# A change to a kernel

A Trainium2 kernel in raw Bass. Each change is traced through the code before it is run; then its result is given, and at the end why.

## The inputs

From the reference program:

~~~python
kernel_name = 'mk_adaln_d2_jaxref_r8_4ce3cd'
~~~

The reference program's inputs, by name, type and shape:

~~~text
L0_attn_x: float32 [1, 2048, 256]
L0_attn_slope_rate: float32 [16, 1, 1]
L0_attn_W_qkvu: float32 [1024, 256]
L0_attn_W_out: float32 [256, 256]
L0_ffn_w_gate_router: float32 [8, 256]
L0_ffn_w_gate_proj: float32 [8, 96, 256]
L0_ffn_w_up_proj: float32 [8, 96, 256]
L0_ffn_w_down_proj: float32 [8, 256, 96]
L0_c: float32 [1, 256]
L0_wmod: float32 [256, 1536]
L1_attn_W_K: float32 [16, 128, 256]
L1_attn_W_Q: float32 [16, 128, 256]
L1_attn_W_V: float32 [16, 128, 256]
L1_attn_W_O: float32 [256, 2048]
L1_ffn_gate_w: float32 [8, 256]
L1_ffn_base_gate_up: float32 [256, 1408]
L1_ffn_base_down: float32 [704, 256]
L1_ffn_expert_gate_up: float32 [8, 256, 1408]
L1_ffn_expert_down: float32 [8, 704, 256]
L1_c: float32 [1, 256]
L1_wmod: float32 [256, 1536]
~~~

## The kernel

This version passes the check below. Parts that the changes do not touch are left out, as marked.

~~~python
from contextlib import ExitStack
import concourse.bass as bass
from concourse import mybir
F32 = mybir.dt.float32
F32R = mybir.dt.float32r
I32 = mybir.dt.int32
ALU = mybir.AluOpType
ACT = mybir.ActivationFunctionType
AX = mybir.AxisListType
P = 128
LN_EPS = 1e-5
RMS_EPS = 1e-6
LEAST_GATE = 0.25
MASKED = -1e10
LOWEST = -3.0e38
class Turn:
    def __init__(self):
        self.fixed, self.round = 0, None
    def at(self):
        return self.fixed if self.round is None else self.fixed + self.round
    def next(self):
        at = self.at()
        self.fixed += 1
        return at
    def enter(self, i, per):
        self.round, self.start, self.per = i * per, self.fixed, per
    def leave(self, rounds):
        assert self.fixed == self.start + self.per, (self.fixed, self.start, self.per)
        self.fixed, self.round = self.start + self.per * rounds, None
def wait(eng, sem, value):
    if isinstance(value, int) and value <= 0:
        return
    eng.wait_ge(sem, value)
def two_blocks(nc, x_in, slope, w_qk, w_kvu, w_out0, router0, gu0, down0, c0, wmod0,
               w_k, w_q, w_v, w_o, router1, gu1, down1, c1, wmod1, out, stop=9):
    S, D = x_in.shape
    NT = S // P
    KB = D // P
    CH = 512
    NC_ = S // CH
    TC = CH // P
    H0 = slope.shape[0]
    D0 = D // H0
    STRIP = 32
    HG = P // STRIP
    G0 = H0 // HG
    H1, _, DH = w_k.shape
    E = router0.shape[1]
    ctx = ExitStack()
    with ctx:
        def sem(name):
            return ctx.enter_context(nc.semaphore(name))
        def sb(name, shape, dt=F32, where=ctx):
            return where.enter_context(nc.sbuf_tensor(name, shape, dt))
        bank = [ctx.enter_context(nc.psum_tensor(f"bank{n}", [P, 512], F32)) for n in range(8)]
        WORK, SIDE = 4, 4
# ... lines 57 to 61 left out
        spare = sb("spare", [P, 1])
# ... lines 63 to 72 left out
        def norm_buffers(where, tag):
            return (sb(f"xhat{tag}", [P, 2 * TC, D], where=where), sb(f"hf{tag}", [P, 4, CH], where=where))
        st = ExitStack()
# ... lines 76 to 124 left out
        st = ExitStack()
        F_L = [down0.shape[1], down1.shape[1]]
        FT = -(-F_L[1] // P)
        FMAX = F_L[1]
# ... lines 129 to 134 left out
        HID = 8
# ... lines 136 to 151 left out
        st = ExitStack()
# ... lines 153 to 156 left out
        V_hi = sb("V_hi", [P, NT, 2 * DH], F32R, where=st)
        V_lo = sb("V_lo", [P, NT, 2 * DH], F32R, where=st)
        SLOT = 4
        def row_width(q, r):
            return (q * TC + r + 1) * P
        def row_start(q, r):
            return sum(row_width(NC_ - 2 + q % 2, a) + SLOT for a in range(r))
        prob = [sb(f"prob{n}", [P, row_start(n, TC)], where=st) for n in range(2)]
        PTR = 4
        pT_hi = sb("pT_hi", [P, PTR, CH], F32R, where=st)
        pT_lo = sb("pT_lo", [P, PTR, CH], F32R, where=st)
        zT_hi = sb("zT_hi", [P, CH], F32R, where=st)
        zT_lo = sb("zT_lo", [P, CH], F32R, where=st)
        wkq = sb("wkq", [P, KB, 4 * DH], where=st)
        wkq_hi = sb("wkq_hi", [P, KB, 4 * DH], F32R, where=st)
        wkq_lo = sb("wkq_lo", [P, KB, 4 * DH], F32R, where=st)
        wv = sb("wv", [P, KB, 2 * DH], where=st)
        wv_hi = sb("wv_hi", [P, KB, 2 * DH], F32R, where=st)
        wv_lo = sb("wv_lo", [P, KB, 2 * DH], F32R, where=st)
# ... lines 176 to 199 left out
        x_done = [sem(f"x_done{n}") for n in range(4)]
# ... lines 201 to 229 left out
        s_split = sem("s_split")
        s_neg = sem("s_neg")
        s_full = sem("s_full")
        s_free = sem("s_free")
# ... lines 234 to 240 left out
        s_zhi = sem("s_zhi")
        s_zlo = sem("s_zlo")
        s_inv = sem("s_inv")
        stored = sem("stored")
        block = ctx.enter_context(nc.Block())
        def mo(n):
            return ((xhat, hf), (xhat_m, hf_m), (xhat_s, hf_s), (xhat_m, hf_m))[n]
        XD = [1 + NT * a for a in (1, gu0.shape[0], H1, gu1.shape[0])]
        A_EXPS = H0 + G0 + 2
        A_BASE = 2 * 2 + NC_ * KB
        A_WORK = 2 * G0 + 6 * TC
        S_RING = 3
        HEAD_WORK = 2 * NC_ + TC * sum(range(1, NC_ + 1)) + NT // 2
        PAIR_WORK = NT // 2 + 2 * HEAD_WORK
        PAIR_SPLIT, PAIR_LOADS = 10, 7 * 16
        HEAD_PT = sum(TC * (q + 1) for q in range(NC_))
        Z_BANK = 7
        ORDER = [[("K", 0, 0)], [("Q", 0, 0)], [("Q", 0, 1)],
                 [("V", 0, 0), ("S", 0, 0)], [("Q", 0, 2)],
                 [("T", 0, 0), ("S", 0, 1)], [("Q", 0, 3)], [("O", 0, 0)],
                 [("T", 0, 1), ("S", 0, 2)], [("Q", 1, 0)], [("O", 0, 1)],
                 [("T", 0, 2), ("S", 0, 3)], [("K", 1, 0)], [("Q", 1, 1)], [("O", 0, 2)],
                 [("T", 0, 3), ("S", 1, 0)], [("Q", 1, 2)], [("O", 0, 3)],
                 [("T", 1, 0), ("S", 1, 1)], [("Q", 1, 3)], [("O", 1, 0)],
                 [("T", 1, 1), ("S", 1, 2)], [("O", 1, 1)],
                 [("T", 1, 2), ("S", 1, 3)], [("O", 1, 2)], [("T", 1, 3)], [("O", 1, 3)]]
        IN_ORDER = [step for line in ORDER for step in line]
        AHEAD = 3
        def parts_of(what, q):
            return {"T": TC * (q + 1), "S": TC * (q + 1), "V": NT // 2}.get(what, 1)
        def take(steps, line):
            runs = [(steps[what](j, q), parts_of(what, q)) for what, j, q in line]
            most = max(n for _, n in runs)
            for p in range(most):
                for run, n in runs:
                    for _ in range((p + 1) * n // most - p * n // most):
                        next(run)
            for run, _ in runs:
                for _ in run:
                    pass
        ROWS_BY = {}
        for what, j, q in IN_ORDER:
            if what == "S":
                ROWS_BY[j, q] = TC * (len(ROWS_BY) + 1)
        def work_of(what, q):
            return {"K": NC_, "Q": 1, "V": NT // 2, "S": TC * (q + 1), "T": 0, "O": TC // 2}[what]
        def work_behind(n):
            return sum(work_of(what, q) for what, _, q in IN_ORDER[:n])
        assert work_behind(len(IN_ORDER)) == PAIR_WORK and PAIR_WORK % S_RING == 0 and 2 * HEAD_PT % 4 == 0
        m_tiles = [[(f * P, min(P, F - f * P)) for f in range(-(-F // P))] for F in F_L]
        m_count = [gu0.shape[0], gu1.shape[0]]
        m_base = [A_BASE + NC_ * A_WORK + NC_ * KB]
        m_base.append(m_base[0] + m_count[0] * 2 * len(m_tiles[0]) * NC_ + 2 * NC_ * KB)
        @block.sync
        def _(sp):
# ... lines 296 to 311 left out
            def load_expert(n, e, before, before_dn):
                gu, dn, F = (gu0, gu1)[n], (down0, down1)[n], F_L[n]
                wait(sp, m_raw[n], before)
                sp.dma_start(mgu[:, :, 0:2 * F], gu[bass.ds(e, 1), :, :].rearrange("a (k p) f -> p (a k) f", p=P)).then_inc(m_gu[n], 16)
                wait(sp, m_raw[n], before_dn)
                full = F // P
                if full:
                    sp.dma_start(mdn[:, 0:full, :], dn[bass.ds(e, 1), 0:full * P, :].rearrange("a (f p) d -> p (a f) d", p=P)).then_inc(m_dn[n], 16)
                sp.dma_start(mdn[0:F - full * P, full, :], dn[bass.ds(e, 1), full * P:F, :].rearrange("a p d -> (a p) d")).then_inc(m_dn[n], 16)
            def mixture(n):
                router = (router0, router1)[n]
                sp.wait_ge(x_done[2 * n], XD[2 * n])
                sp.dma_start(rt[:, :, :], router.rearrange("(k p) e -> p k e", p=P)).then_inc(m_rt[n], 16)
                load_expert(n, 0, 0, 0)
                rounds = (m_count[n] - 1) // 2
                with sp.Fori(0, rounds) as i:
                    for half in range(2):
                        load_expert(n, 2 * i + half + 1, i * 10 + 5 * half + 2, i * 10 + 5 * half + 5)
                if m_count[n] - 2 * rounds == 2:
                    load_expert(n, m_count[n] - 1, 10 * rounds + 2, 10 * rounds + 5)
            if stop >= 1:
                mixture(0)
            if stop >= 2:
                sp.wait_ge(x_done[1], XD[1])
                def load_pair(i):
                    for j in range(2):
                        for a, w in enumerate((w_k, w_q)):
                            sp.dma_start(wkq[:, :, (2 * j + a) * DH:(2 * j + a + 1) * DH],
                                         w[bass.ds(2 * i + j, 1), :, :].rearrange("a (k p) h -> p (a k) h", p=P)).then_inc(s_w, 16)
                        sp.dma_start(wv[:, :, j * DH:(j + 1) * DH],
                                     w_v[bass.ds(2 * i + j, 1), :, :].rearrange("a (k p) h -> p (a k) h", p=P)).then_inc(s_w, 16)
                    sp.dma_start(wo[:, :, :], w_o[bass.ds(2 * i, 2), :, :].rearrange("a p d -> p a d")).then_inc(s_w, 16)
                load_pair(0)
                with sp.Fori(0, H1 // 2 - 1) as i:
                    sp.wait_ge(s_split, i * PAIR_SPLIT + PAIR_SPLIT)
                    load_pair(i + 1)
            if stop >= 3:
# ... lines 349 to 356 left out
        def _(pool):
            def rounded(out_, in_):
                ones_ = one[:, :].rearrange("p (a b) -> p a b", a=1).to_broadcast(list(in_.shape))
                return pool.tensor_tensor(out_, in_, ones_, ALU.mult)
# ... lines 361 to 413 left out
            def split_expert(n, half, at, loads):
# ... lines 415 to 419 left out
                pool.tensor_tensor(gu_lo[half][:, :, 0:2 * F], mgu[:, :, 0:2 * F],
                                   gu_hi[half][:, :, 0:2 * F].bitcast(F32), ALU.subtract).then_inc(m_raw[n], 1)
                pool.wait_ge(m_dn[n], loads * 16 * dmas)
                pool.wait_ge(m_raw[n], at + 2)
# ... lines 424 to 428 left out
                pool.tensor_tensor(dn_lo[half][:, 0:nt, :], mdn[:, 0:nt, :],
                                   dn_hi[half][:, 0:nt, :].bitcast(F32), ALU.subtract).then_inc(m_raw[n], 1)
            def mixture(n):
                pool.wait_ge(x_done[2 * n], XD[2 * n])
                F, tiles = F_L[n], m_tiles[n]
                last = len(tiles) - 1
# ... lines 435 to 446 left out
                T = m_count[n]
# ... lines 448 to 460 left out
            if stop >= 2:
                pool.wait_ge(x_done[1], XD[1])
                pool.memset(negmask[:, :], 0.0).then_inc(s_neg, 1)
                pool.wait_ge(s_neg, 1)
# ... lines 465 to 467 left out
                def split_pair(pair, used):
                    at = pair * PAIR_SPLIT
                    pool.wait_ge(s_w, pair * PAIR_LOADS + PAIR_LOADS)
                    def split(hi, lo, raw, step):
                        rounded(hi, raw).then_inc(s_split, 1)
                        pool.wait_ge(s_split, at + step + 1)
                        pool.tensor_tensor(lo, raw, hi.bitcast(F32), ALU.subtract).then_inc(s_split, 1)
                    used(after["S", 0, 0])
                    split(wv_hi[:, :, :], wv_lo[:, :, :], wv[:, :, :], 0)
                    for j in range(2):
                        used(after["Q", j, NC_ - 1])
                        c = slice(2 * j * DH, (2 * j + 2) * DH)
                        split(wkq_hi[:, :, c], wkq_lo[:, :, c], wkq[:, :, c], 2 + 2 * j)
                    for j in range(2):
                        pool.tensor_tensor(wo[:, j, :], wo[:, j, :], gates[1][:, 0, :], ALU.mult).then_inc(s_split, 1)
                    pool.wait_ge(s_split, at + 8)
                    used(PAIR_WORK)
                    split(wo_hi[:, :, :], wo_lo[:, :, :], wo[:, :, :], 8)
                split_pair(0, lambda work: None)
                with pool.Fori(0, H1 // 2 - 1) as i:
                    split_pair(i + 1, lambda work: pool.wait_ge(s_full, i * PAIR_WORK + work))
            if stop >= 3:
                mixture(1)
        @block.vector
        def _(dve):
            work = Turn()
            for n in range(2):
# ... lines 495 to 510 left out
                dve.tensor_scalar(gsgn[:, :, :], g, 0.0, 2.0, ALU.is_ge, ALU.mult).then_inc(mod_step, 1)
                dve.scalar_tensor_tensor(gabs[:, :, :], g, -1.0, g, ALU.mult, ALU.max).then_inc(mod_step, 1)
                dve.wait_ge(mod_step, 5 * n + 3)
                dve.tensor_scalar(gabs[:, :, :], gabs[:, :, :], LEAST_GATE, None, ALU.max).then_inc(mod_step, 1)
                dve.wait_ge(mod_step, 5 * n + 4)
                dve.scalar_tensor_tensor(g, gsgn[:, :, :], -1.0, gabs[:, :, :], ALU.add, ALU.mult).then_inc(mod_step, 1)
            def norm(n):
                xh, hfb = mo(n)
                layer, v = n // 2, 2 * (n % 2)
                if n:
                    dve.wait_ge(x_done[n - 1], XD[n - 1])
                for t in range(NT):
                    if n == 0 and t % TC == 0:
                        dve.wait_ge(x_loaded[t // TC], 16)
                    dve.bn_stats(stats[:, t, :], x[:, t, :]).then_inc(n_step[n], 1)
                dve.wait_ge(n_step[n], NT)
                dve.tensor_tensor(msum[:, :], stats[:, :, 1], stats[:, :, 4], ALU.add).then_inc(n_step[n], 1)
                dve.tensor_tensor(mdif[:, :], stats[:, :, 1], stats[:, :, 4], ALU.subtract).then_inc(n_step[n], 1)
                dve.tensor_tensor(vsum[:, :], stats[:, :, 2], stats[:, :, 5], ALU.add).then_inc(n_step[n], 1)
                dve.wait_ge(n_step[n], NT + 3)
                dve.tensor_tensor(mdif[:, :], mdif[:, :], mdif[:, :], ALU.mult).then_inc(n_step[n], 1)
                dve.tensor_scalar(msum[:, :], msum[:, :], 0.5, None, ALU.mult).then_inc(n_step[n], 1)
                dve.wait_ge(n_step[n], NT + 4)
                dve.scalar_tensor_tensor(vsum[:, :], mdif[:, :], D / 4, vsum[:, :], ALU.mult, ALU.add).then_inc(n_step[n], 1)
                dve.wait_ge(n_std[n], 1)
                dve.reciprocal(rstd[:, :], rstd[:, :]).then_inc(n_step[n], 1)
                dve.wait_ge(n_step[n], NT + 7)
                first = work.at()
                lo_of = lambda u: (h_lo[:, u % KB, u // KB * CH:(u // KB + 1) * CH], h_hi[:, u % KB, u // KB * CH:(u // KB + 1) * CH])
                def lo_part(u):
                    lo, hi = lo_of(u)
                    dve.wait_ge(n_hi[n], u + 1)
                    dve.tensor_tensor(lo, hfb[:, u % 4, :], hi.bitcast(F32), ALU.subtract).then_inc(n_lo[n], 1)
                def turned(c):
                    for k in range(KB):
                        u, at = c * KB + k, work.next()
                        dve.wait_ge(work_full, at + 1)
                        dve.tensor_scalar(hfb[:, u % 4, :], bank[at % WORK][:, :], cols[layer][:, v + 1, k:k + 1],
                                          cols[layer][:, v, k:k + 1], ALU.mult, ALU.add).then_inc(work_free, 1)
                        if u >= 1:
                            lo_part(u - 1)
                for c in range(NC_):
                    if c >= 2:
                        dve.wait_ge(work_full, first + KB * (c - 1))
                    for t in range(c * TC, (c + 1) * TC):
                        dve.tensor_scalar(xh[:, t % (2 * TC), :], x[:, t, :], msum[:, t:t + 1], rstd[:, t:t + 1],
                                          ALU.subtract, ALU.mult).then_inc(n_xhat[n], 1)
                    if c >= 1:
                        turned(c - 1)
                turned(NC_ - 1)
                lo_part(NC_ * KB - 1)
            def tables():
                dve.wait_ge(consts, 8)
                dve.tensor_copy(lag[:, :], lag_i[:, :]).then_inc(a_tab, 1)
                dve.tensor_copy(rowf[:, :], rowi[:, :]).then_inc(a_tab, 1)
                dve.tensor_copy(endf[:, :], endi[:, :]).then_inc(a_tab, 1)
                dve.wait_ge(a_loaded[3], 16)
                dve.tensor_scalar(nslope[:, :], nslope[:, :], -1.0, None, ALU.mult).then_inc(a_tab, 1)
                dve.wait_ge(a_loaded[4], 16 * HG)
                dve.tensor_scalar(nslope_s[:, :], nslope_s[:, :], -1.0, None, ALU.mult).then_inc(a_tab, 1)
                dve.wait_ge(a_tab, 5)
                dve.tensor_scalar(lag[:, :], lag[:, :], 0.0, None, ALU.max).then_inc(a_tab, 1)
# ... lines 573 to 585 left out
                    def by_token(t):
                        at = work.next()
                        dve.wait_ge(a_ks, token(t) + 1)
                        dve.tensor_tensor(kd[:, t % 2, :, 0:D0], ksil[:, t % 2, :].rearrange("p (h d) -> p h d", d=D0),
                                          kdec[:, :].rearrange("p (h a) -> p h a", a=1).to_broadcast([P, H0, D0]), ALU.mult).then_inc(a_kd, 1)
                        dve.tensor_copy(vt[:, t % 2, :], bank[(work.fixed - 1) % WORK][:, D:2 * D]).then_inc(work_free, 1)
                        work.next()
                        dve.wait_ge(work_full, at + 2)
                        dve.tensor_copy(ut[:, t % 2, :], bank[(work.fixed - 1) % WORK][:, 0:D]).then_inc(work_free, 1)
                    def out_lo(t):
                        at = work.next()
                        dve.wait_ge(a_ohi, token(t) + 1)
                        dve.tensor_tensor(oT_lo[:, t, :], bank[(work.fixed - 1) % WORK][:, 0:D], oT_hi[:, t, :].bitcast(F32),
                                          ALU.subtract).then_inc(work_free, 1)
# ... lines 600 to 641 left out
                def done(ins):
                    step[0] += 1
                    ins.then_inc(m_top[n], 1)
                    dve.wait_ge(m_top[n], step[0])
# ... lines 646 to 672 left out
                        def lo_part():
                            u = lo.next()
                            w = tiles[f_of[0]][1]
                            f_of[0] += 1
                            dve.wait_ge(m_hi[n], u + 1)
                            s = (lo.fixed - 1) % HID
                            dve.tensor_tensor(hid_lo[0:w, s, :], hid[0:w, (lo.fixed - 1) % 2, :], hid_hi[0:w, s, :].bitcast(F32),
                                              ALU.subtract).then_inc(m_lo[n], 1)
# ... lines 681 to 717 left out
            def softmax_attention():
# ... lines 719 to 722 left out
                exps = Turn()
                dve.memset(rinv[:, :, :], 0.0).then_inc(s_free, S_RING)
                dve.memset(spare[:, :], 0.0).then_inc(x_done[2], 1)
                dve.wait_ge(s_neg, 2)
                def projected(lo, hi, scale=None):
                    u, b = work_s.next(), bank[(work_s.fixed - 1) % S_RING]
                    dve.wait_ge(s_hi, his.next() + 1)
                    src = b[:, :]
                    if len(lo.shape) == 3:
                        src = src.rearrange("p (t h) -> p t h", t=2)
                    if scale is None:
                        dve.tensor_tensor(lo, src, hi.bitcast(F32), ALU.subtract).then_inc(s_free, 1)
                    else:
                        dve.scalar_tensor_tensor(lo, src, scale, hi.bitcast(F32), ALU.mult, ALU.subtract).then_inc(s_free, 1)
                def keys(j, q):
                    for c in range(NC_):
                        projected(KT_lo[:, c * CH:(c + 1) * CH], KT_hi[:, c * CH:(c + 1) * CH])
                    yield
                def queries(j, q):
                    projected(QT_lo[:, q % 2, :], QT_hi[:, q % 2, :], DH ** -0.5)
                    yield
                def values(j, q):
                    for t in range(0, NT, 2):
                        projected(V_lo[:, t:t + 2, :], V_hi[:, t:t + 2, :])
                        yield
                def scores(j, q):
                    p = prob[q % 2]
                    for r in range(TC):
                        at0, width = row_start(q, r), row_width(q, r)
                        for c in range(q + 1):
# ... lines 753 to 758 left out
                            if c < q:
                                ins.then_inc(s_free, 1)
                            else:
                                dve.tensor_tensor(p[:, at0 + width - P:at0 + width], b[:, n:n + P], negmask[:, :], ALU.add).then_inc(s_free, 1)
                                dve.wait_ge(s_free, u + 1 + S_RING)
                                rows.next()
                                dve.tensor_reduce(nmax[:, q, r:r + 1], p[:, at0 + width - P:at0 + width + q + (r > 0)], AX.X,
                                                  ALU.max, negate=True).then_inc(s_row, 1)
                            yield
                def turned(j, q):
                    for kt in range(TC * (q + 1)):
                        if kt >= AHEAD:
                            yield
                        r0 = max(0, kt - TC * q) * P
                        u = pt.next()
                        s = (pt.fixed - 1) % 4
                        dve.wait_ge(s_phi, u + 1)
                        dve.tensor_tensor(pT_lo[:, s, r0:CH], bank[S_RING + s][:, r0:CH], pT_hi[:, s, r0:CH].bitcast(F32),
                                          ALU.subtract).then_inc(s_plo, 1)
                    for _ in range(AHEAD):
                        yield
                    dve.wait_ge(s_zhi, z.next() + 1)
                    dve.tensor_tensor(zT_lo[:, :], bank[Z_BANK][:, :], zT_hi[:, :].bitcast(F32), ALU.subtract).then_inc(s_zlo, 1)
                def outputs(j, q):
                    e = exps.next()
                    dve.wait_ge(s_exp, ROWS_BY[j, q] + rounds_rows())
                    dve.reciprocal(rinv[:, q, :], rsum[:, q, :]).then_inc(s_inv, 1)
                    dve.wait_ge(s_inv, e + 1)
                    dve.wait_ge(x_done[2], added.at() + 1)
                    for t in range(TC):
                        if t % 2 == 0:
                            u = work_s.next()
                            dve.wait_ge(s_full, u + 1)
                            b = bank[(work_s.fixed - 1) % S_RING]
                        k = q * TC + t
                        ins = dve.scalar_tensor_tensor(x[:, k, :], b[:, t % 2 * D:(t % 2 + 1) * D], rinv[:, q, t:t + 1], x[:, k, :],
                                                       ALU.mult, ALU.add)
                        added.next()
                        ins.then_inc(x_done[2], 1)
                        if t % 2:
                            dve.wait_ge(x_done[2], added.at() + 1)
                            dve.memset(spare[:, :], 0.0).then_inc(s_free, 1)
                    yield
                steps = {"K": keys, "Q": queries, "V": values, "S": scores, "T": turned, "O": outputs}
                with dve.Fori(0, H1 // 2) as i:
                    rounds_rows = lambda: i * (2 * NT)
                    work_s.enter(i, PAIR_WORK)
                    for turn, per in ((pt, 2 * HEAD_PT), (added, 2 * NT), (rows, 2 * NT), (z, 2 * NC_),
                                      (his, NT // 2 + 4 * NC_), (exps, 2 * NC_)):
                        turn.enter(i, per)
                    for line in ORDER:
                        take(steps, line)
                for turn in (work_s, pt, added, rows, z, his, exps):
                    turn.leave(H1 // 2)
            tables()
            norm(0)
            linear_attention()
            if stop >= 1:
                norm(1)
                mixture(0)
            if stop >= 2:
# ... lines 820 to 825 left out
        def _(act):
# ... lines 827 to 833 left out
            def norm(n):
                _, hfb = mo(n)
                act.wait_ge(n_step[n], NT + 6)
                act.activation(rstd[:, :], vsum[:, :], ACT.Sqrt, scale=1.0 / D, bias=eps_ln[:, :]).then_inc(n_std[n], 1)
                for u in range(NC_ * KB):
                    at = work.next()
                    act.wait_ge(work_free, at + 1)
                    act.activation(h_hi[:, u % KB, u // KB * CH:(u // KB + 1) * CH], hfb[:, u % 4, :], ACT.Copy).then_inc(n_hi[n], 1)
            def tables():
                act.wait_ge(a_tab, 6)
                for g in range(G0):
                    for r in range(HG):
                        h = g * HG + r
                        act.activation(decay[:, r, g, :], lag[:, :], ACT.Exp, scale=nslope[:, h:h + 1]).then_inc(a_exp, 1)
                for g in range(G0):
                    act.activation(qdec[:, g, :], rowf[:, :], ACT.Exp, scale=nslope_s[:, g:g + 1]).then_inc(a_exp, 1)
                act.activation(kdec[:, :], nslope[:, :], ACT.Exp, scale=endf[:, :]).then_inc(a_exp, 1)
                act.activation(bdec[:, :], nslope_s[:, :], ACT.Exp, scale=float(P)).then_inc(a_exp, 1)
            def linear_attention():
                with act.Fori(0, NC_) as i:
                    work.enter(i, A_WORK)
                    token = lambda t: i * TC + t
                    for g in range(G0):
                        for dst in (qT, kT):
                            at = work.next()
                            act.wait_ge(work_full, at + 1)
                            act.activation(dst[:, g, :], bank[(work.fixed - 1) % WORK][:, :], ACT.Silu).then_inc(a_silu, 1)
                    def by_token(t):
                        at = work.next()
                        act.wait_ge(work_full, at + 1)
                        act.activation(ksil[:, t % 2, :], bank[(work.fixed - 1) % WORK][:, 0:D], ACT.Silu).then_inc(a_ks, 1)
                        work.next()
                    def out_hi(t):
                        at = work.next()
                        act.wait_ge(work_full, at + 1)
                        act.activation(oT_hi[:, t, :], bank[(work.fixed - 1) % WORK][:, 0:D], ACT.Copy).then_inc(a_ohi, 1)
                    by_token(0)
                    for t in range(TC):
                        if t < TC - 1:
                            by_token(t + 1)
                        if t >= 1:
                            out_hi(t - 1)
                        at = work.next()
                        act.wait_ge(work_full, at + 1)
                        act.activation(osq[:, :], bank[(work.fixed - 1) % WORK][:, 0:D], ACT.Square,
                                       accum_out=ssq[:, t:t + 1]).then_inc(a_sq, 1)
                        work.next()
                    out_hi(TC - 1)
                    act.wait_ge(a_sq, i * TC + TC)
                    act.activation(rms[:, :], ssq[:, :], ACT.Sqrt, scale=1.0 / D, bias=eps_rms[:, :]).then_inc(a_std, 1)
                    work.fixed += TC
                work.leave(NC_)
# ... lines 886 to 893 left out
                        def hi_part(f, at):
                            w = tiles[f][1]
                            hi.next()
                            act.wait_ge(work_free, at + 2)
                            act.activation(hid_hi[0:w, (hi.fixed - 1) % HID, :], hid[0:w, (hi.fixed - 1) % 2, :],
                                           ACT.Copy).then_inc(m_hi[n], 1)
# ... lines 900 to 922 left out
            def softmax_attention():
                work_s, pt, z, rows = Turn(), Turn(), Turn(), Turn()
                def projected(hi, scale=1.0):
                    u, b = work_s.next(), bank[(work_s.fixed - 1) % S_RING]
                    src = b[:, :]
                    if len(hi.shape) == 3:
                        src = src.rearrange("p (t h) -> p t h", t=2)
                    act.wait_ge(s_full, u + 1)
                    act.activation(hi, src, ACT.Copy, scale=scale).then_inc(s_hi, 1)
                def keys(j, q):
                    for c in range(NC_):
                        projected(KT_hi[:, c * CH:(c + 1) * CH])
                    yield
                def queries(j, q):
                    projected(QT_hi[:, q % 2, :], DH ** -0.5)
                    yield
                def values(j, q):
                    for t in range(0, NT, 2):
                        projected(V_hi[:, t:t + 2, :])
                        yield
                def scores(j, q):
                    for r in range(TC):
                        at0, width = row_start(q, r), row_width(q, r)
                        for c in range(q):
                            work_s.fixed += 1
                            yield
                        work_s.fixed += 1
                        act.wait_ge(s_row, rows.next() + 1)
                        act.activation(prob[q % 2][:, at0:at0 + width], prob[q % 2][:, at0:at0 + width], ACT.Exp,
                                       bias=nmax[:, q, r:r + 1], accum_out=rsum[:, q, r:r + 1]).then_inc(s_exp, 1)
                        yield
                def turned(j, q):
                    for kt in range(TC * (q + 1)):
                        if kt >= AHEAD:
                            yield
                        r0 = max(0, kt - TC * q) * P
                        u = pt.next()
                        s = (pt.fixed - 1) % 4
                        act.wait_ge(s_pt, u + 1)
                        act.activation(pT_hi[:, s, r0:CH], bank[S_RING + s][:, r0:CH], ACT.Copy).then_inc(s_phi, 1)
                    for _ in range(AHEAD):
                        yield
                    act.wait_ge(s_z, z.next() + 1)
                    act.activation(zT_hi[:, :], bank[Z_BANK][:, :], ACT.Copy).then_inc(s_zhi, 1)
                def outputs(j, q):
                    work_s.fixed += TC // 2
                    yield
                steps = {"K": keys, "Q": queries, "V": values, "S": scores, "T": turned, "O": outputs}
                with act.Fori(0, H1 // 2) as i:
                    for turn, per in ((work_s, PAIR_WORK), (pt, 2 * HEAD_PT), (z, 2 * NC_), (rows, 2 * NT)):
                        turn.enter(i, per)
                    for line in ORDER:
                        take(steps, line)
                for turn in (work_s, pt, z, rows):
# ... lines 977 to 990 left out
        def _(pe):
            work = Turn()
            def work_bank():
                at = work.next()
                wait(pe, work_free, at + 1 - WORK)
                return bank[(work.fixed - 1) % WORK]
            def three(dst, lhs, rhs, first, last):
                for a, b in ((0, 0), (0, 1), (1, 0)):
                    ins = pe.matmul(dst, lhs[a], rhs[b], start=first and (a, b) == (0, 0),
                                    stop=last and (a, b) == (1, 0), skip_group_check=True)
                return ins
# ... lines 1002 to 1019 left out
            def norm(n):
                xh, _ = mo(n)
                for c in range(NC_):
                    pe.wait_ge(n_xhat[n], (c + 1) * TC)
                    for k in range(KB):
                        b = work_bank()
                        for t in range(TC):
                            ins = pe.transpose(b[:, t * P:(t + 1) * P], xh[:, (c * TC + t) % (2 * TC), k * P:(k + 1) * P], ident[:, :])
                        ins.then_inc(work_full, 1)
# ... lines 1029 to 1044 left out
                    def by_token(t):
                        for c0_, c1_ in ((0, 2 * D), (2 * D, 3 * D)):
                            b = work_bank()
                            for k in range(KB):
                                ins = three(b[:, 0:c1_ - c0_], [h[:, k, t * P:(t + 1) * P] for h in hc],
                                            [w[:, k, c0_:c1_] for w in (wkvu_hi, wkvu_lo)], k == 0, k == KB - 1)
                            ins.then_inc(work_full, 1)
                        return work.at()
                    def turn_out(t, gated):
                        b = work_bank()
                        pe.wait_ge(work_free, gated + 1)
                        for k in range(KB):
                            ins = pe.transpose(b[:, k * P:(k + 1) * P], ou[:, t % 2, k * P:(k + 1) * P], ident[:, :])
                        ins.then_inc(work_full, 1)
                        return work.at()
# ... lines 1060 to 1156 left out
            def softmax_attention():
# ... lines 1158 to 1161 left out
                def ring():
                    at = work_s.next()
                    pe.wait_ge(s_free, at + 1)
                    return bank[(work_s.fixed - 1) % S_RING]
                def read(at):
                    pe.wait_ge(s_free, at + 1 + S_RING)
                def keys(j, q):
                    pe.wait_ge(s_split, rounds_of(PAIR_SPLIT) + 4 + 2 * j)
                    for c in range(NC_):
                        b = ring()
                        for k in range(KB):
                            ins = three(b[:, :], [w[:, k, 2 * j * DH:(2 * j + 1) * DH] for w in (wkq_hi, wkq_lo)],
                                        [a[:, k, c * CH:(c + 1) * CH] for a in h], k == 0, k == KB - 1)
                        ins.then_inc(s_full, 1)
                    key_at[j] = work_s.at() - 1
                    yield
                def queries(j, q):
                    b = ring()
                    query_at[j, q] = work_s.at() - 1
                    for k in range(KB):
                        ins = three(b[:, :], [w[:, k, (2 * j + 1) * DH:(2 * j + 2) * DH] for w in (wkq_hi, wkq_lo)],
                                    [a[:, k, q * CH:(q + 1) * CH] for a in h], k == 0, k == KB - 1)
                    ins.then_inc(s_full, 1)
                    yield
                def values(j, q):
                    pe.wait_ge(s_split, rounds_of(PAIR_SPLIT) + 2)
                    for t in range(NT):
                        if t % 2 == 0:
                            b = ring()
                        for k in range(KB):
                            ins = three(b[:, t % 2 * 2 * DH:(t % 2 + 1) * 2 * DH], [a[:, k, t * P:(t + 1) * P] for a in h],
                                        [w[:, k, :] for w in (wv_hi, wv_lo)], t % 2 == 0 and k == 0, k == KB - 1)
                        if t % 2:
                            ins.then_inc(s_full, 1)
                            value_at[0] = work_s.at() - 1
                            yield
                def scores(j, q):
                    read(query_at[j, q])
                    read(key_at[j])
                    for r in range(TC):
                        for c in range(q + 1):
# ... lines 1203 to 1209 left out
                            yield
                def turn(j, q, kt, s):
                    p = prob[q % 2]
                    for r in range(max(0, kt - TC * q), TC):
                        if kt == 0:
                            pe.wait_ge(s_exp, rows_at[j, q, r])
                        at0 = row_start(q, r) + kt * P
                        ins = pe.transpose(bank[S_RING + s][:, r * P:(r + 1) * P], p[:, at0:at0 + P], ident[:, :])
                    ins.then_inc(s_pt, 1)
                def turned(j, q):
                    count, ahead = TC * (q + 1), AHEAD
                    first = pt.fixed
                    for kt in range(min(ahead, count)):
                        turn(j, q, kt, (first + kt) % 4)
                    if q == 0:
                        read(value_at[0])
                    for kt in range(count):
                        s, r0 = (first + kt) % 4, max(0, kt - TC * q) * P
                        pe.wait_ge(s_plo, pt.next() + 1)
                        ins = three(bank[Z_BANK][:, r0:CH], [a[:, kt, j * DH:(j + 1) * DH] for a in (V_hi, V_lo)],
                                    [a[:, s, r0:CH] for a in (pT_hi, pT_lo)], kt == 0, kt == count - 1)
                        if kt + ahead < count:
                            turn(j, q, kt + ahead, (first + kt + ahead) % 4)
                        if kt == count - 1:
                            ins.then_inc(s_z, 1)
                            z.next()
                            z_at[j, q] = z.at()
                        yield
                def outputs(j, q):
                    if j == 0 and q == 0:
                        pe.wait_ge(s_split, rounds_of(PAIR_SPLIT) + PAIR_SPLIT)
                    for t in range(TC):
                        if t % 2 == 0:
                            b = ring()
                        if t == 0:
                            pe.wait_ge(s_zlo, z_at[j, q])
                        ins = three(b[:, t % 2 * D:(t % 2 + 1) * D], [a[:, t * P:(t + 1) * P] for a in (zT_hi, zT_lo)],
                                    [w[:, j, :] for w in (wo_hi, wo_lo)], t % 2 == 0, True)
                        if t % 2:
                            ins.then_inc(s_full, 1)
                    yield
                steps = {"K": keys, "Q": queries, "V": values, "S": scores, "T": turned, "O": outputs}
                with pe.Fori(0, H1 // 2) as i:
                    rounds_of = lambda per: i * per
                    for turn_, per in ((work_s, PAIR_WORK), (pt, 2 * HEAD_PT), (z, 2 * NC_), (rows, 2 * NT)):
                        turn_.enter(i, per)
                    for line in ORDER:
                        take(steps, line)
# ... lines 1258 to 1272 left out
    def a(name):
        return np.asarray(inputs[name])
# ... lines 1275 to 1298 left out
def kernel(**inputs):
# ... lines 1300 to 1304 left out
    for name, a in arrays_of(inputs).items():
        arrays[f"in_{name}_dram"] = a
        args.append(nc.dram_tensor(f"in_{name}_dram", a.shape, mybir.dt.from_np(a.dtype), kind="ExternalInput").ap())
    shape = arrays["in_x_dram"].shape
    args.append(nc.dram_tensor("out_0_dram", shape, F32, kind="ExternalOutput").ap())
# ... lines 1310 to 1313 left out
~~~

## The check

Each version is built for the chip and then run in the instruction-level simulator with its race detector on. The run must end, and the outputs must be finite and agree with the reference within bounds. A version can fail by a data race, a semaphore race, a deadlock, NaN or inf, wrong values, a read of memory that it has not written, or a refusal by the build. The simulator fills memory that was never written with NaN and refuses most reads of bytes that still belong to an earlier tile.

## Change 1, to the kernel above

~~~diff
--- before.py
+++ after.py
@@ -162,11 +162,11 @@
         def row_start(q, r):
             return sum(row_width(NC_ - 2 + q % 2, a) + SLOT for a in range(r))
         prob = [sb(f"prob{n}", [P, row_start(n, TC)], where=st) for n in range(2)]
-        PTR = 4
+        PTR = 3
         pT_hi = sb("pT_hi", [P, PTR, CH], F32R, where=st)
         pT_lo = sb("pT_lo", [P, PTR, CH], F32R, where=st)
-        zT_hi = sb("zT_hi", [P, CH], F32R, where=st)
-        zT_lo = sb("zT_lo", [P, CH], F32R, where=st)
+        zT_hi = sb("zT_hi", [P, 2, CH], F32R, where=st)
+        zT_lo = sb("zT_lo", [P, 2, CH], F32R, where=st)
         wkq = sb("wkq", [P, KB, 4 * DH], where=st)
         wkq_hi = sb("wkq_hi", [P, KB, 4 * DH], F32R, where=st)
         wkq_lo = sb("wkq_lo", [P, KB, 4 * DH], F32R, where=st)
@@ -246,6 +246,7 @@
         def mo(n):
             return ((xhat, hf), (xhat_m, hf_m), (xhat_s, hf_s), (xhat_m, hf_m))[n]
         XD = [1 + NT * a for a in (1, gu0.shape[0], H1, gu1.shape[0])]
+        XD[2] = 2 + NT // 2 * H1
         A_EXPS = H0 + G0 + 2
         A_BASE = 2 * 2 + NC_ * KB
         A_WORK = 2 * G0 + 6 * TC
@@ -254,16 +255,17 @@
         PAIR_WORK = NT // 2 + 2 * HEAD_WORK
         PAIR_SPLIT, PAIR_LOADS = 10, 7 * 16
         HEAD_PT = sum(TC * (q + 1) for q in range(NC_))
-        Z_BANK = 7
+        PT_RING, Z_BANK = 3, 6
         ORDER = [[("K", 0, 0)], [("Q", 0, 0)], [("Q", 0, 1)],
-                 [("V", 0, 0), ("S", 0, 0)], [("Q", 0, 2)],
-                 [("T", 0, 0), ("S", 0, 1)], [("Q", 0, 3)], [("O", 0, 0)],
-                 [("T", 0, 1), ("S", 0, 2)], [("Q", 1, 0)], [("O", 0, 1)],
-                 [("T", 0, 2), ("S", 0, 3)], [("K", 1, 0)], [("Q", 1, 1)], [("O", 0, 2)],
-                 [("T", 0, 3), ("S", 1, 0)], [("Q", 1, 2)], [("O", 0, 3)],
-                 [("T", 1, 0), ("S", 1, 1)], [("Q", 1, 3)], [("O", 1, 0)],
-                 [("T", 1, 1), ("S", 1, 2)], [("O", 1, 1)],
-                 [("T", 1, 2), ("S", 1, 3)], [("O", 1, 2)], [("T", 1, 3)], [("O", 1, 3)]]
+                 [("S", 0, 0), ("V", 0, 0)], [("Q", 0, 2)],
+                 [("S", 0, 1), ("T", 0, 0)], [("Q", 0, 3)], [("Z", 0, 0)],
+                 [("S", 0, 2), ("T", 0, 1)], [("Q", 1, 0)], [("O", 0, 0)], [("Z", 0, 1)],
+                 [("S", 0, 3), ("T", 0, 2)], [("K", 1, 0)], [("Q", 1, 1)], [("O", 0, 1)], [("Z", 0, 2)],
+                 [("S", 1, 0), ("T", 0, 3)], [("Q", 1, 2)], [("O", 0, 2)], [("Z", 0, 3)],
+                 [("S", 1, 1), ("T", 1, 0)], [("Q", 1, 3)], [("O", 0, 3)], [("Z", 1, 0)],
+                 [("S", 1, 2), ("T", 1, 1)], [("O", 1, 0)], [("Z", 1, 1)],
+                 [("S", 1, 3), ("T", 1, 2)], [("O", 1, 1)], [("Z", 1, 2)],
+                 [("T", 1, 3)], [("O", 1, 2)], [("Z", 1, 3)], [("O", 1, 3)]]
         IN_ORDER = [step for line in ORDER for step in line]
         AHEAD = 3
         def parts_of(what, q):
@@ -273,7 +275,9 @@
             most = max(n for _, n in runs)
             for p in range(most):
                 for run, n in runs:
-                    for _ in range((p + 1) * n // most - p * n // most):
+                    done = (p * n // most, (p + 1) * n // most) if n == most else \
+                        (min(n, -(-p * n // (most - 1))), min(n, -(-(p + 1) * n // (most - 1))))
+                    for _ in range(done[1] - done[0]):
                         next(run)
             for run, _ in runs:
                 for _ in run:
@@ -283,10 +287,10 @@
             if what == "S":
                 ROWS_BY[j, q] = TC * (len(ROWS_BY) + 1)
         def work_of(what, q):
-            return {"K": NC_, "Q": 1, "V": NT // 2, "S": TC * (q + 1), "T": 0, "O": TC // 2}[what]
+            return {"K": NC_, "Q": 1, "V": NT // 2, "S": TC * (q + 1), "T": 0, "Z": 0, "O": TC // 2}[what]
         def work_behind(n):
             return sum(work_of(what, q) for what, _, q in IN_ORDER[:n])
-        assert work_behind(len(IN_ORDER)) == PAIR_WORK and PAIR_WORK % S_RING == 0 and 2 * HEAD_PT % 4 == 0
+        assert work_behind(len(IN_ORDER)) == PAIR_WORK and PAIR_WORK % S_RING == 0
         m_tiles = [[(f * P, min(P, F - f * P)) for f in range(-(-F // P))] for F in F_L]
         m_count = [gu0.shape[0], gu1.shape[0]]
         m_base = [A_BASE + NC_ * A_WORK + NC_ * KB]
@@ -472,7 +476,7 @@
                         rounded(hi, raw).then_inc(s_split, 1)
                         pool.wait_ge(s_split, at + step + 1)
                         pool.tensor_tensor(lo, raw, hi.bitcast(F32), ALU.subtract).then_inc(s_split, 1)
-                    used(after["S", 0, 0])
+                    used(after["V", 0, 0])
                     split(wv_hi[:, :, :], wv_lo[:, :, :], wv[:, :, :], 0)
                     for j in range(2):
                         used(after["Q", j, NC_ - 1])
@@ -770,21 +774,24 @@
                         if kt >= AHEAD:
                             yield
                         r0 = max(0, kt - TC * q) * P
-                        u = pt.next()
-                        s = (pt.fixed - 1) % 4
+                        u, s = pt.next(), kt % PTR
                         dve.wait_ge(s_phi, u + 1)
                         dve.tensor_tensor(pT_lo[:, s, r0:CH], bank[S_RING + s][:, r0:CH], pT_hi[:, s, r0:CH].bitcast(F32),
                                           ALU.subtract).then_inc(s_plo, 1)
                     for _ in range(AHEAD):
                         yield
+                def head_out(j, q):
                     dve.wait_ge(s_zhi, z.next() + 1)
-                    dve.tensor_tensor(zT_lo[:, :], bank[Z_BANK][:, :], zT_hi[:, :].bitcast(F32), ALU.subtract).then_inc(s_zlo, 1)
+                    dve.tensor_tensor(zT_lo[:, q % 2, :], bank[Z_BANK + q % 2][:, :], zT_hi[:, q % 2, :].bitcast(F32),
+                                      ALU.subtract).then_inc(s_zlo, 1)
+                    yield
                 def outputs(j, q):
                     e = exps.next()
                     dve.wait_ge(s_exp, ROWS_BY[j, q] + rounds_rows())
                     dve.reciprocal(rinv[:, q, :], rsum[:, q, :]).then_inc(s_inv, 1)
                     dve.wait_ge(s_inv, e + 1)
                     dve.wait_ge(x_done[2], added.at() + 1)
+                    dve.wait_ge(s_free, work_s.at() + S_RING)
                     for t in range(TC):
                         if t % 2 == 0:
                             u = work_s.next()
@@ -793,23 +800,25 @@
                         k = q * TC + t
                         ins = dve.scalar_tensor_tensor(x[:, k, :], b[:, t % 2 * D:(t % 2 + 1) * D], rinv[:, q, t:t + 1], x[:, k, :],
                                                        ALU.mult, ALU.add)
-                        added.next()
-                        ins.then_inc(x_done[2], 1)
                         if t % 2:
-                            dve.wait_ge(x_done[2], added.at() + 1)
-                            dve.memset(spare[:, :], 0.0).then_inc(s_free, 1)
+                            ins.then_inc(s_free, 1)
+                        else:
+                            added.next()
+                            ins.then_inc(x_done[2], 1)
                     yield
-                steps = {"K": keys, "Q": queries, "V": values, "S": scores, "T": turned, "O": outputs}
+                steps = {"K": keys, "Q": queries, "V": values, "S": scores, "T": turned, "Z": head_out, "O": outputs}
                 with dve.Fori(0, H1 // 2) as i:
                     rounds_rows = lambda: i * (2 * NT)
                     work_s.enter(i, PAIR_WORK)
-                    for turn, per in ((pt, 2 * HEAD_PT), (added, 2 * NT), (rows, 2 * NT), (z, 2 * NC_),
+                    for turn, per in ((pt, 2 * HEAD_PT), (added, NT), (rows, 2 * NT), (z, 2 * NC_),
                                       (his, NT // 2 + 4 * NC_), (exps, 2 * NC_)):
                         turn.enter(i, per)
                     for line in ORDER:
                         take(steps, line)
                 for turn in (work_s, pt, added, rows, z, his, exps):
                     turn.leave(H1 // 2)
+                dve.wait_ge(s_free, work_s.at() + S_RING)
+                dve.memset(spare[:, :], 0.0).then_inc(x_done[2], 1)
             tables()
             norm(0)
             linear_attention()
@@ -956,18 +965,19 @@
                         if kt >= AHEAD:
                             yield
                         r0 = max(0, kt - TC * q) * P
-                        u = pt.next()
-                        s = (pt.fixed - 1) % 4
+                        u, s = pt.next(), kt % PTR
                         act.wait_ge(s_pt, u + 1)
                         act.activation(pT_hi[:, s, r0:CH], bank[S_RING + s][:, r0:CH], ACT.Copy).then_inc(s_phi, 1)
                     for _ in range(AHEAD):
                         yield
+                def head_out(j, q):
                     act.wait_ge(s_z, z.next() + 1)
-                    act.activation(zT_hi[:, :], bank[Z_BANK][:, :], ACT.Copy).then_inc(s_zhi, 1)
+                    act.activation(zT_hi[:, q % 2, :], bank[Z_BANK + q % 2][:, :], ACT.Copy).then_inc(s_zhi, 1)
+                    yield
                 def outputs(j, q):
                     work_s.fixed += TC // 2
                     yield
-                steps = {"K": keys, "Q": queries, "V": values, "S": scores, "T": turned, "O": outputs}
+                steps = {"K": keys, "Q": queries, "V": values, "S": scores, "T": turned, "Z": head_out, "O": outputs}
                 with act.Fori(0, H1 // 2) as i:
                     for turn, per in ((work_s, PAIR_WORK), (pt, 2 * HEAD_PT), (z, 2 * NC_), (rows, 2 * NT)):
                         turn.enter(i, per)
@@ -1218,23 +1228,24 @@
                     ins.then_inc(s_pt, 1)
                 def turned(j, q):
                     count, ahead = TC * (q + 1), AHEAD
-                    first = pt.fixed
                     for kt in range(min(ahead, count)):
-                        turn(j, q, kt, (first + kt) % 4)
+                        turn(j, q, kt, kt % PTR)
                     if q == 0:
                         read(value_at[0])
                     for kt in range(count):
-                        s, r0 = (first + kt) % 4, max(0, kt - TC * q) * P
+                        s, r0 = kt % PTR, max(0, kt - TC * q) * P
                         pe.wait_ge(s_plo, pt.next() + 1)
-                        ins = three(bank[Z_BANK][:, r0:CH], [a[:, kt, j * DH:(j + 1) * DH] for a in (V_hi, V_lo)],
+                        ins = three(bank[Z_BANK + q % 2][:, r0:CH], [a[:, kt, j * DH:(j + 1) * DH] for a in (V_hi, V_lo)],
                                     [a[:, s, r0:CH] for a in (pT_hi, pT_lo)], kt == 0, kt == count - 1)
                         if kt + ahead < count:
-                            turn(j, q, kt + ahead, (first + kt + ahead) % 4)
+                            turn(j, q, kt + ahead, (kt + ahead) % PTR)
                         if kt == count - 1:
                             ins.then_inc(s_z, 1)
                             z.next()
                             z_at[j, q] = z.at()
                         yield
+                def head_out(j, q):
+                    yield
                 def outputs(j, q):
                     if j == 0 and q == 0:
                         pe.wait_ge(s_split, rounds_of(PAIR_SPLIT) + PAIR_SPLIT)
@@ -1243,12 +1254,12 @@
                             b = ring()
                         if t == 0:
                             pe.wait_ge(s_zlo, z_at[j, q])
-                        ins = three(b[:, t % 2 * D:(t % 2 + 1) * D], [a[:, t * P:(t + 1) * P] for a in (zT_hi, zT_lo)],
+                        ins = three(b[:, t % 2 * D:(t % 2 + 1) * D], [a[:, q % 2, t * P:(t + 1) * P] for a in (zT_hi, zT_lo)],
                                     [w[:, j, :] for w in (wo_hi, wo_lo)], t % 2 == 0, True)
                         if t % 2:
                             ins.then_inc(s_full, 1)
                     yield
-                steps = {"K": keys, "Q": queries, "V": values, "S": scores, "T": turned, "O": outputs}
+                steps = {"K": keys, "Q": queries, "V": values, "S": scores, "T": turned, "Z": head_out, "O": outputs}
                 with pe.Fori(0, H1 // 2) as i:
                     rounds_of = lambda per: i * per
                     for turn_, per in ((work_s, PAIR_WORK), (pt, 2 * HEAD_PT), (z, 2 * NC_), (rows, 2 * NT)):
~~~

### Trace

1. The hunks, in order.
   - `PTR` goes 4 to 3. `zT_hi`/`zT_lo` gain a second slot.
   - `XD[2] = 2 + NT // 2 * H1`.
   - `PT_RING, Z_BANK = 3, 6`. `ORDER` gets "Z" steps, S before T or V in a line, and later O steps.
   - `take` spreads the shorter run differently. `work_of` gets "Z": 0, and the `% 4` assert term goes.
   - Pool waits on `after["V", 0, 0]`.
   - DVE: slots by `kt % PTR`, `head_out`, `outputs` with a `s_free` wait and fewer `x_done[2]` increments, `added` per `NT`, and a tail wait plus memset.
   - ACT: slots by `kt % PTR`, `head_out`.
   - PE: slots by `kt % PTR`, bank `Z_BANK + q % 2`, empty `head_out`, `zT` slot `q % 2`.

2. Space. `pT_hi` and `pT_lo` each lose 512*4 = 2048 bytes per partition. `zT_hi` and `zT_lo` each gain 2048. The net change is 0. Banks: work ring 0-2, transposes 3-5, Z 6 and 7. They are disjoint, and all eight exist.

3. `take`. `ORDER` has q up to 3, so NC_ = 4, TC = 4, NT = 16.
   - In line [S00, V00], most = 8. V moves one per pass. S (n = 4) has cumulative ceil(4(p+1)/7): 1, 2, 2, 3, 3, 4, 4, then min(4, 5) = 4.
   - In [S10, T03], S has n = 4 against 15: 1 at p = 0, and 4 by p = 11.
   - Does `most - 1` become 0? Only when most = 1, and then n == most takes the other arm.
   - Does any run yield too few times? PE `turned` yields count times; ACT and DVE yield count - 3, then 3. `head_out` yields once, and `parts_of` defaults to 1. All engines share `take`, so ring numbers agree.

4. Transpose ring of 3 with AHEAD 3, on T(0,0) (count 4). PE turns kt 0, 1, 2 into banks 3, 4, 5, waits `s_plo` >= 1, multiplies kt 0 and turns kt 3 into bank 3.
   - Is bank 3 free? `pe.wait_ge(s_plo, pt.next() + 1)` means DVE has read it, and DVE had waited `s_phi` from ACT.
   - Is `pT_hi` slot 0 free when ACT writes kt 3? ACT waits `s_pt` >= 4, on a transpose issued after kt 0's matmuls. The Trainium skill's TensorE page states that MATMULs start and complete in program order. DVE's `pT_lo` write follows through `s_phi`.
   - The next step, T(0,1), starts at slot 0 again, last used by kt 3. PE has waited for that `s_plo` and issued its matmuls before the new turn. Slot choice by kt is identical on all three engines, so losing divisibility by 4 is harmless. Middle trip kt = 7 of T(0,2) uses slot 1, freed by kt 4.

5. Can the three engines lock in `turned`? PE chunk 0 needs lo 0; ACT and DVE chunk 0 give 0, 1, 2. DVE chunk c >= 1 needs turn c + 2, issued in PE chunk c - 1. PE chunk c needs lo c, already emitted by DVE. S parts come first in every pass on every engine and need only earlier ring releases. No cycle.

6. Z banks. T(0,2) restarts bank 6. Is T(0,0)'s result read? O(0,0) precedes the line [S03, T02], and PE there waits `s_zlo` for `z_at[0, 0]`. Likewise O(0,1) before T(0,3), O(0,2) before T(1,0), O(0,3) before T(1,1), O(1,0) before T(1,2), O(1,1) before T(1,3), and O(1,2), O(1,3) before the next round's T(0,0), T(0,1). The start matmul at kt 0 has r0 = 0 and covers the bank.
   ACT overwrites `zT_hi[q % 2]` only after `s_z` of T(j,q), which on PE follows O two steps back. Z order equals T order, 8 per round, matching `2 * NC_`.
   O(0,0) on PE waits for DVE's Z(0,0), which DVE meets before its own O(0,0). The last line is T(1,3), O(1,2), Z(1,3), O(1,3), also forward only.

7. Other reused buffers under delayed O.
   - `rsum[:, 0]` and `nmax[:, 0]`: S(1,0) rewrites them. O(0,0), with its `s_exp` wait and its reciprocal followed by `s_inv`, is two lines earlier. O(0,1) precedes S(1,1), O(0,2) precedes S(1,2), O(0,3) precedes S(1,3). The wrap to the next round also holds.
   - `prob[q % 2]`: S(0,2) comes after T(0,0), and S(1,0) after T(0,2). DVE writes only after `s_full` of a matmul behind those transposes.
   - `QT` slot 0: Q(0,2) after S(0,0), Q(1,0) after S(0,2). `KT`: K(1,0) after S(0,3).
   - V is written before T(0,0), which calls `read(value_at[0])`.

8. `outputs`. Bank b is read at even t with an `x_done[2]` increment and at odd t with `s_free`. Can PE overwrite b while the even read is open? Both are DVE instructions in order; the Trainium skill's PSUM page calls the VectorE queue strict FIFO, and its VectorE page has a pipe flush between ops. The odd instruction's completion therefore follows the even read. Printed `scores` has a similar shape, `ins` without an increment before a `tensor_tensor` with one, though lines between are left out.
   Same-engine read after write on x: O(1,q) reads what O(0,q) wrote. Even tiles are covered by `x_done[2]` >= `added.at() + 1`, odd ones by `dve.wait_ge(s_free, work_s.at() + S_RING)`. Before O(0,0) of round 0, `s_free` holds 3 plus exactly the work numbered below at, all incremented by DVE, so the wait is reachable and exact.

9. Counts. Each O gives `added` 2; 8 per round make 16 = NT. Over H1 // 2 rounds that is NT*H1/2, plus the opening memset 1 and the closing memset 1, equal to `XD[2]`. The closing memset waits for all of `s_free`, so odd tiles have landed before norm(3) or the mixture can pass. `leave` precedes that wait, so `work_s.at()` is the total.

10. Pool. V's weights must survive until V's last matmul. V now follows S in the line, so the count after V covers both. `after` is in left-out lines; the existing keys S and Q suggest a table over steps, but it is not printed. The Q thresholds still cover K and Q of each head, and the waits rise in order.

11. The riskiest new access is the turn into the three-bank ring directly behind its consumer; the `s_plo` wait closes it. The removed `spare` memset is closed by FIFO completion and the new `s_free` waits. No fault was found. What remains is the unseen `after` table, the unseen part of `scores`, and how strictly the detector treats the even read. The forecast is a pass.

Verdict before the run: it passes the check (chance of passing: 86 in 100).

### Result

The version failed with a data race.

~~~text
RaceCondition: Single-core race (core 0)
READ(wkq_hi) without proper synchronization with prior op WRITE(wkq_hi) which is Pool instruction #99, but this READ is only synchronized with Pool instructions through #98.
Prior Instruction I-426 :  PL TensorTensor out=[dt.float32r@wkq_hi_set+256:[[1024, 128], [512, 2], [1, 256]]] in=[dt.float32@wkq_set+256:[[1024, 128], [512, 2], [1, 256]], dt.float32@one_set:[[1, 128], [0, 2], [0, 256]]] op=AluOpType.mult  update:S[s_split]++1
Current Instruction I-6994 :  PE Matmult wait:S[s_free]>=R[PE_tmp_6991] out=[dt.float32@bank1_set:[[512, 128], [1, 512]]] in=[dt.float32r@h_hi_set:[[4096, 128], [1, 512]], dt.float32r@wkq_hi_set+384:[[1024, 128], [1, 128]]] start_tensor_calc=True stop_tensor_calc=False tile_size=(128, 128) tile_position=(0, 0) 
~~~

## Trying a fix

I-6994 reads `wkq_hi` from column 384 into bank1, so it is Q(1,0). Pool #99 writes columns 256 to 511: the `hi` half for j = 1, fifth `s_split` increment; `lo` gives the sixth. PE is ordered only through #98, the fourth, by K(0,0)'s wait for `4 + 2 * j`. `queries` has no `s_split` wait. In the old `ORDER`, O(0,0) preceded Q(1,0), and its wait for `PAIR_SPLIT`, 10, covered the weights. The changed line `[("Q", 1, 0)], [("O", 0, 0)]` puts it behind; K(1,0), which waits for 6, is later still. A repair must give Q(1,0) a count of 6. Waiting in `queries` keeps the new order and asks nothing of `wo`. Q(0,q) follows K(0,0), V waits for 2, and O(0,0) still waits for 10 before any use of `wo_hi`.

~~~diff
--- before.py
+++ after.py
@@ -1187,4 +1187,6 @@
                     yield
                 def queries(j, q):
+                    if q == 0:
+                        pe.wait_ge(s_split, rounds_of(PAIR_SPLIT) + 4 + 2 * j)
                     b = ring()
                     query_at[j, q] = work_s.at() - 1
~~~

Count 6 of the round orders both halves of the j = 1 weights before Q(1,0); later queries of that head follow on PE. Pool's sixth increment needs only loads and, in later rounds, work of the round before, so no cycle arises. No count or buffer changes. The remaining risk is a second fault of the change that this race hid, in the delayed `outputs` or in left-out lines; the printed waits look sufficient. Chance of passing: 88 in 100.

The patched version passed the check.

The pass confirms that Q(1,0) lacked the wait for its weights and that no second fault trips the check. It proves nothing about hunks taken singly, and the patched version was not run on a chip. The patch cures the fault and gives up no part of the new `ORDER`; PE waits only for writes that these matmuls need. For j = 0 the wait repeats K(0,0)'s, and no other printed place needs mending.

## Why change 1 failed

The deciding rule is that engines are ordered only through semaphores; the Trainium skill's architecture page states it and calls unsynced access to the same memory a real hazard. Before the change, the wait for all ten increments in O(0,0), made for `wo_hi`, happened to protect Q(1,0) too. A chip could therefore read stale or half-split weights; whether its timing would expose that was not run.

The trace in hindsight. Step 10 fell short. It asked only whether Pool could overwrite weights too early ("The Q thresholds still cover K and Q of each head") and never whether Pool had written them before PE read them. Step 7 listed "Q(1,0) after S(0,2)" for `QT` reuse only, and step 6 listed where each O now sits without listing the wait for `PAIR_SPLIT` that moved with O(0,0). Step 11 then went wrong: it named the turn into the three-bank ring as the riskiest new access and forecast a pass, while the unprotected read was in Q(1,0).

The printed PE code had just three `s_split` waits: in `keys` (4 + 2j), `values` (2) and `outputs` at j = 0, q = 0 (10). Walking the new `ORDER` with them gives 4, 2, then Q(1,0) with only 4 met, while its columns need 6. That was enough to forecast the race before the run, unless a wait stood in the left-out lines; the message shows that none covered this read.

Step 8 also leaned on a pipe flush between VectorE ops; the page it cites calls that a start-to-start gap and not a data-visibility fence, so it is weak support. The step's conclusion was not contradicted: the patched version keeps that code and passed.

To carry over. When a schedule table is reordered, list each engine's producer waits at their new positions and check that every consumer, here each Q step, still follows a wait high enough for its own weights, since a wait inside a moved step may have covered others.
